# A change to a kernel

A Trainium2 kernel in raw Bass. Each change is traced through the code before it is run; then its result is given, and at the end why.

## The inputs

From the reference program:

~~~python
kernel_name = 'mk_conv_preact_d4_conv_nchw256_r4_baff97'
~~~

The reference program's inputs, by name, type and shape:

~~~text
x: float32 [32, 64, 28, 28]
L0_conv_fc1_w: float32 [16, 64]
L0_conv_fc2_w: float32 [256, 16]
L0_conv_fc2_b: float32 [256]
L0_conv_weight: float32 [4, 64, 64, 3, 3]
L1_conv_weight: float32 [64, 64, 3, 3]
L1_conv_w_scale: float32 [4]
L1_conv_ps_scale_p: float32 [4]
L1_conv_ps_scale_n: float32 [4]
L3_conv_w_proj: float32 [192, 64]
L3_conv_b_proj: float32 [192]
L3_conv_gn_w: float32 [64]
L3_conv_gn_b: float32 [64]
L3_conv_w_out: float32 [64, 64]
L3_conv_b_out: float32 [64]
~~~

## The kernel

This version passes the check below. Parts that the changes do not touch are left out, as marked.

~~~python
from contextlib import ExitStack
import numpy as np
import concourse.bass as bass
from concourse import mybir
B, C, H, W = 32, 64, 28, 28
T = H * W
NP = B // 2
HC = H // 2
CH = HC * W
BANK = 512
HID, KEXP = 16, 4
NG, GC = 4, 16
HP, WP = H + 2, W + 2
FLAT = HP * WP - 2
NH, DK = 4, 16
# ... lines 16 to 21 stand in the diff
F32, BF16, F16 = mybir.dt.float32, mybir.dt.bfloat16, mybir.dt.float16
ALU = mybir.AluOpType
ACT = mybir.ActivationFunctionType
AX = mybir.AxisListType
FIELDS = [
    ("ident", 128), ("pair_mean", 128), ("fold", 64), ("dct", TT),
    ("fc1", 2 * HID), ("fc2", KEXP * 128), ("fc2_b", KEXP),
    ("l1_sw", NG), ("l1_sps", NG), ("l1_sign", 1),
    ("wq", 128), ("wk", 128), ("wv", 128), ("bq", 1), ("bk", 1), ("bv", 128),
    ("gn_w", 1), ("gn_b", 1), ("w_out", C), ("b_out", 1),
# ... lines 32 to 41 left out
ROWS_HM, ROWS_L, ROWS_ALL = DK * 6, DK * 7, DK * 7 + 2
def build(nc, x_in, params, w0_in, w1_in, out):
    ctx = ExitStack()
    with ctx:
        def sb(name, shape, dt=F32):
            return ctx.enter_context(nc.sbuf_tensor(name, shape, dt))
        def sem(name):
            return ctx.enter_context(nc.semaphore(name))
        x = sb("x", [128, NP, T])
        par = sb("par", [128, PARAMS])
        def P(name, rows=128):
            return par[0:rows, AT[name][0]:AT[name][1]]
# ... lines 54 to 57 left out
        gmean = sb("gmean", [128, NP])
# ... lines 59 to 61 left out
        tot = sb("tot", [128, NP])
        root = sb("root", [128, NP])
        tmp = sb("tmp", [128, NP])
        mean1 = sb("mean1", [128, NP])
# ... lines 66 to 72 stand in the diff
            n = int(np.prod(shape[1:])) * mybir.dt.size(dt) // 4
            a = arena[0:shape[0], cut[0]:cut[0] + n]
            cut[0] += n
            assert cut[0] <= ARENA, cut[0]
            if dt is not F32:
                a = a.bitcast(dt)
            names = " ".join("abcde"[:len(shape) - 1])
            if len(shape) > 2:
                a = a.rearrange(f"p ({names}) -> p {names}", **dict(zip("abcde", shape[1:])))
            return a
        w0 = part([128, KEXP, C * 9])
        agg = part([128, C * 9])
        aggd = part([128, 9, 2, C])
        convw = [part([128, 9, 128]) for _ in range(2)]
        pad0 = [part([128, HP, WP]) for _ in range(2)]
# ... lines 88 to 107 left out
        capped = part([128, T], BF16)
        quant = [part([128, NG, T], BF16) for _ in range(4)]
        end1 = cut[0]
        cut[0] = 0
        xn2 = [part([128, T]) for _ in range(2)]
        x_t = [part([TT, NT, 128]) for _ in range(2)]
        row_dct = [part([128, T]) for _ in range(2)]
        row_t = [part([TT, NT, 128]) for _ in range(2)]
        end2 = cut[0]
        cut[0] = 0
        qs = [part([128, NH, T], BF16) for _ in range(4)]
        ks = [part([128, NH, T], BF16) for _ in range(4)]
        vs = [part([TT, NT, NH, 2 * DK]) for _ in range(4)]
        probs = [[part([TT, T]) for _ in range(NH)] for _ in range(2)]
        xs = part([128, T])
        q32 = part([128, T])
        k32 = part([128, T])
# ... lines 125 to 134 stand in the diff
        ps = ctx.enter_context(nc.psum_tensor("ps", [128, 8, BANK], F32))
        def two(bank, cols=CH, rows=slice(0, 128)):
            return ps[rows, bank:bank + 2, 0:cols]
        def halves(a):
            return a.rearrange("p (c n) -> p c n", c=2)
        def xp(p):
            return x[:, bass.ds(p, 1), :].rearrange("p a t -> p (a t)")
        def col(a, p):
            return a[:, bass.ds(p, 1)]
        def lin(f, s0, i, per):
            return f(s0) if i is None else i * (f(s0 + per) - f(s0)) + f(s0)
# ... lines 146 to 178 left out
        s_xs = sem("s_xs")
        s_pool = sem("s_pool")
        s_stack = [sem(f"s_stack{n}") for n in range(2)]
        s_mrow = sem("s_mrow")
        s_s = sem("s_s")
# ... lines 184 to 193 stand in the diff
                    for e in (nc.sync.engine, nc.gpsimd.engine, nc.vector.engine)}
        s_init = sem("s_init")
        block = ctx.enter_context(nc.Block())
        AHEAD = 6
        def has_qk(s):
            return s % 2 == 1 and (s + 3) // 2 < NP
        def has_v(s):
            return s % 2 == 0 and (s + 2) // 2 < NP
        def has_out(s):
# ... lines 203 to 209 stand in the diff
                if has_max(s, u):
                    yield u, "max"
                if u == U_MT and s + 1 < B:
                    yield u, "mt"
                if u == U_Q and has_qk(s):
                    yield u, "q"
                if u == U_K and has_qk(s):
                    yield u, "k"
                if u == U_V and has_v(s):
                    yield u, "v"
                if u == U_OUT and has_out(s):
                    yield u, "out"
        FIRST = ["q", "k", "v"] + ["max"] * NU + ["mt"] + ["q", "k"] + ["max"] * AHEAD
# ... lines 223 to 229 stand in the diff
            return 1 + sum(has_v(t) for t in range(s))
        def n_out(s):
# ... lines 232 to 238 stand in the diff
            for s in range(4):
                step(s, None)
            with eng.Fori(0, STEP_LOOP[1]) as i:
                for j in range(4):
                    step(4 + j, i)
            for s in range(B - 4, B):
                step(s, None)
        def pair_steps(step, eng):
            for p in range(4):
                step(p, None)
            with eng.Fori(0, PAIR_LOOP[1]) as i:
                for j in range(2):
                    step(4 + j, i)
            for p in (NP - 2, NP - 1):
                step(p, None)
        def at_pair(p, i):
            return p if i is None else 2 * i + p
        def wait_apart(eng, semaphore, value):
            eng.wait_ge(semaphore, value)
            if not isinstance(value, int):
                eng.sem_inc(s_passed[eng.engine], 1)
        @block.sync
        def _(sp):
            sp.dma_start(par[:, :], params).then_inc(s_par, 16)
            x_dram = x_in.rearrange("(n i) c h w -> (i c) n (h w)", i=2)
            out_dram = out.rearrange("(n i) c h w -> (i c) n (h w)", i=2)
            for q in range(4):
# ... lines 266 to 269 left out
                if q == 0:
                    sp.dma_start(w0[:, :, :].rearrange("p k n -> p (k n)"), w0_in).then_inc(s_par, 16)
            sp.dma_start(w1_raw.rearrange("p g y n -> p (g y n)"), w1_in).then_inc(s_w1, 16)
            def shift_step(p, i):
                wait_apart(sp, s_split, lin(lambda q: q + 1, p, i, 2))
                for im in range(2):
                    if p >= 1:
                        wait_apart(sp, s_psum1, lin(lambda q: 8 * (q - 1) + 4 * im + 4, p, i, 2))
                    for g in range(NG):
                        for k in range(2):
                            src = split1[im * C + g * GC:im * C + (g + 1) * GC, k, :]
                            over = bass.AP(src.tensor, src.offset, [list(src.ap)[0], [1, 3], [1, FLAT]])
                            sp.dma_start(shifted[im][k * 3 * GC:(k + 1) * 3 * GC, g, 0:FLAT],
                                         over).then_inc(s_shift[im], 16)
            pair_steps(shift_step, sp)
            def stack(im, s, i):
                to = (s + 3) % 4
                for h in range(NH):
                    r = im * C + h * DK
                    qp, kp = q_parts[r:r + DK, :, :], k_parts[r:r + DK, :, :]
                    for part in range(2):
                        rows = slice(part * 3 * DK, (part + 1) * 3 * DK)
                        sp.dma_start(qs[to][rows, h, :],
                                     qp[:, part:part + 1, :].to_broadcast([DK, 3, T])).then_inc(s_stack[im], 16)
                        sp.dma_start(ks[to][rows, h, :], kp[:, :, :]).then_inc(s_stack[im], 16)
# ... lines 295 to 305 stand in the diff
            minus_max(0, -1, None)
# ... lines 307 to 312 stand in the diff
                        wait_apart(sp, s_s, lin(lambda t: NU * t, s, i, 4))
                    stack(0, s, i)
                if has_v(s):
# ... lines 316 to 326 stand in the diff
            l3_steps(l3_dma, sp)
            sp.wait_ge(s_done, NP)
            sp.dma_start(out_dram[:, NP - 1, :], x[:, NP - 1, :]).then_inc(s_out, 16)
            sp.wait_ge(s_out, 16 * NP)
        @block.gpsimd
        def _(pool):
            def low(p, i):
                pool.wait_ge(s_hi, lin(lambda q: q + 1, p, i, 2))
                nc.gpsimd.tensor_tensor(
                    split1[:, 1, :].rearrange("p (y x) -> p y x", y=HP)[:, 1:1 + H, 1:1 + W],
                    xn1[:, :].rearrange("p (y x) -> p y x", y=H),
# ... lines 338 to 386 stand in the diff
            def roots(layer):
                act.wait_ge(s_var, layer + 1)
                nc.scalar.activation(root[:, :], tot[:, :], ACT.Sqrt).then_inc(s_root, 1)
            roots(0)
            act.wait_ge(s_l0v, 3)
            nc.scalar.activation(prob[:, :, :], logit[:, :, :], ACT.Exp).then_inc(s_l0s, 1)
            def l0(p, i):
# ... lines 394 to 396 left out
                nc.scalar.activation(convw[p % 2][:, :, :].rearrange("p (b t) n -> p b (t n)", b=3),
                                     ps[:, 0:3, 0:3 * 128], ACT.Copy).then_inc(s_convw, 1)
            pair_steps(l0, act)
            roots(1)
            def l1(p, i):
# ... lines 402 to 405 left out
                nc.scalar.activation(
                    split1[:, 0, :].rearrange("p (y x) -> p y x", y=HP)[:, 1:1 + H, 1:1 + W],
                    xn1[:, :].rearrange("p (y x) -> p y x", y=H), ACT.Copy).then_inc(s_hi, 1)
                if p >= 1:
                    quantise(p - 1, i)
            def quantise(p, i):
                for u in range(2 * NG):
# ... lines 413 to 415 left out
                    nc.scalar.activation(halves(rounded[u % 4]), two(2 * (u % 2)), ACT.Identity,
                                         bias=magic[:, 0:1], scale=ratio[:, u % NG:u % NG + 1]
# ... lines 418 to 422 left out
            def l2(p, i):
                for k, to in ((0, x_t), (2, row_t)):
                    act.wait_ge(s_t2, lin(lambda q: 4 * q + k + 1, p, i, 2))
                    for b, (t0, t1) in enumerate(((0, 4), (4, NT))):
                        nc.scalar.activation(
                            to[p % 2][:, t0:t1, :].rearrange("p t n -> p (t n)"),
                            ps[0:TT, 4 * (k // 2) + b, 0:(t1 - t0) * 128], ACT.Copy).then_inc(s_e2, 1)
# ... lines 430 to 435 stand in the diff
                    act.wait_ge(s_s, lin(lambda t: NU * t + u + 1, s, i, 4))
                    if s >= 1 or jt >= 2:
# ... lines 438 to 450 stand in the diff
                pe.wait_ge(s_stat, 2 * layer + 1)
                nc.tensor.matmul(ps[:, bank, 0:NP], P("pair_mean"), chan[:, :],
                                 start=True, stop=True).then_inc(s_gmean, 1)
                pe.wait_ge(s_stat, 2 * layer + 2)
                nc.tensor.matmul(ps[:, bank, NP:2 * NP], P("pair_mean"), tot[:, :],
# ... lines 456 to 459 left out
            nc.tensor.matmul(ps[0:2 * HID, 6, 0:NP], P("fc1"), pooled[:, :], start=True, stop=True).then_inc(s_l0t, 1)
            pe.wait_ge(s_l0v, 2)
            for k in range(KEXP):
                last = nc.tensor.matmul(ps[:, 5, k * NP:(k + 1) * NP],
                                        P("fc2", 2 * HID)[:, k * 128:(k + 1) * 128],
# ... lines 465 to 494 left out
            def l1_conv(p, i):
                for im in range(2):
                    pe.wait_ge(s_shift[im], lin(lambda q: 32 * NG * (q + 1), p, i, 2))
# ... lines 498 to 530 left out
            def l2(p, i):
# ... lines 532 to 542 left out
                for t in range(NT):
                    last = nc.tensor.matmul(ps[:, 2 + t // 4, (t % 4) * TT:(t % 4 + 1) * TT],
                                            x_t[q2][:, t, :], P("dct", TT), start=True, stop=True)
# ... lines 546 to 549 left out
                for t in range(NT):
                    last = nc.tensor.transpose(
                        ps[0:TT, 4 + t // 4, (t % 4) * 128:(t % 4 + 1) * 128],
                        row_dct[q2][:, t * TT:(t + 1) * TT], P("ident"))
# ... lines 554 to 557 left out
                for t in range(NT):
                    last = nc.tensor.matmul(ps[:, 6 + t // 4, (t % 4) * TT:(t % 4 + 1) * TT],
                                            row_t[q2][:, t, :], P("dct", TT), start=True, stop=True)
                last.then_inc(s_t2, 1)
# ... lines 562 to 677 stand in the diff
            chain = [0, 0, None]
            def link(ins, apart=False):
                chain[0] += 1
                ins.then_inc(s_dve, 1)
                n = chain[0]
                n = n if chain[2] is None else chain[2] * chain[1] + n
                if apart:
                    wait_apart(dve, s_dve, n)
                else:
                    dve.wait_ge(s_dve, n)
            def stats(p):
                for c in range(2):
                    last = v.bn_stats(bn[:, c, :], halves(xp(p))[:, c, :])
                link(last, apart=True)
                link(v.bn_aggr(mv_pair[:, :], bn[:, :, :].rearrange("p a b -> p (a b)")))
                link(v.tensor_scalar(mv[:, bass.ds(p, 1), :].rearrange("p a b -> p (a b)"), mv_pair[:, :],
                                     1.0, None, ALU.mult))
            def group_stats(layer, mean, var, gm, gr, bank=7):
# ... lines 696 to 700 left out
                v.tensor_tensor(tot[:, :], tot[:, :], var, ALU.add).then_inc(s_stat, 1)
                dve.wait_ge(s_gmean, 2 * layer + 2)
                v.tensor_scalar(tot[:, :], ps[:, bank, NP:2 * NP], EPS, None, ALU.add).then_inc(s_var, 1)
# ... lines 704 to 709 left out
            def normalise(to, p, like=None):
                src = xp(p) if like is None else like(xp(p))
                return v.tensor_scalar(to, src, col(gmean, p), col(grstd, p), ALU.subtract, ALU.mult)
            def looped(step, eng_range, links):
                first, rounds, size = eng_range
# ... lines 715 to 721 left out
            v.memset(aggd[:, :, :, :], 0.0).then_inc(s_init, 1)
            for b in pad0:
                last = v.memset(b[:, :, :], 0.0)
            last.then_inc(s_init, 1)
            dve.wait_ge(s_init, 2)
# ... lines 727 to 732 left out
            v.tensor_tensor(pooled[:, :], dev[:, :], grstd[:, :], ALU.mult).then_inc(s_l0v, 1)
            dve.wait_ge(s_l0t, 1)
            v.tensor_scalar(hid[:, :], ps[0:2 * HID, 6, 0:NP], 0.0, None, ALU.max).then_inc(s_l0v, 1)
# ... lines 736 to 741 left out
            v.tensor_tensor(logit[:, :, :], logit[:, :, :],
                            lmax[:, :].unsqueeze(2).to_broadcast([128, NP, KEXP]), ALU.subtract).then_inc(s_l0v, 1)
# ... lines 744 to 834 left out
            def add_sums(p, i):
                pr = at_pair(p, i)
                dve.wait_ge(s_sum, lin(lambda q: q + 1, p, i, 2))
                v.tensor_tensor(halves(xp(pr)), halves(xp(pr)), two(4 + 2 * (p % 2)), ALU.add).then_inc(s_sumx, 1)
# ... lines 839 to 853 left out
            def l2(p, i):
                pr = at_pair(p, i)
                dve.wait_ge(s_t2, lin(lambda q: 4 * q + 2, p, i, 2))
                for b, (t0, t1) in enumerate(((0, 4), (4, NT))):
                    v.tensor_copy(
                        row_dct[p % 2].rearrange("p (v y) -> p y v", y=H)[:, 4 * t0:4 * t1, :],
                        ps[:, 2 + b, 0:(t1 - t0) * TT].rearrange("p (y v) -> p y v", v=W)).then_inc(s_v2, 1)
# ... lines 861 to 863 left out
                for b, (t0, t1) in enumerate(((0, 4), (4, NT))):
                    xc = xp(pr).rearrange("p (k v) -> p v k", v=W)[:, 4 * t0:4 * t1, :]
                    v.tensor_tensor(xc, xc, ps[:, 6 + b, 0:(t1 - t0) * TT].rearrange("p (v k) -> p v k", k=H),
                                    ALU.add).then_inc(s_v2, 1)
# ... lines 868 to 875 left out
            group_stats(3, mv[:, :, 0], mv[:, :, 1], gmean, grstd)
            link(v.tensor_tensor(mean1[:, :], dev[:, :], grstd[:, :], ALU.mult))
            link(v.tensor_tensor(rstd1[:, :], grstd[:, :], grstd[:, :], ALU.mult))
            link(v.tensor_tensor(rstd1[:, :], rstd1[:, :], mv[:, :, 1], ALU.mult))
            group_stats(4, mean1[:, :], rstd1[:, :], shift3, scale3)
            link(v.tensor_scalar(scale3[:, :], scale3[:, :], P("gn_w"), None, ALU.mult))
# ... lines 882 to 988 stand in the diff
    def put(name, value, rows=slice(0, 128)):
        par[rows, AT[name][0]:AT[name][1]] = value
    def diag2(m):
# ... lines 992 to 995 left out
    put("ident", np.eye(128, dtype=f))
# ... lines 997 to 1002 left out
    put("dct", np.kron(np.eye(4, dtype=f), d.T), slice(0, TT))
    put("fc1", diag2(a["L0_conv_fc1_w"].T))
# ... lines 1005 to 1016 left out
    put("bq", np.tile(b[:, 0].reshape(C), 2)[:, None])
    put("bk", np.tile(b[:, 1].reshape(C), 2)[:, None])
    put("bv", np.broadcast_to(np.tile(b[:, 2].reshape(C), 2), (128, 128)))
# ... lines 1020 to 1024 left out
    put("b_out", np.tile(a["L3_conv_b_out"], 2)[:, None])
# ... lines 1026 to 1030 left out
def kernel(**inputs):
# ... lines 1032 to 1037 left out
    args = [nc.dram_tensor(n, v.shape, mybir.dt.from_np(v.dtype), kind="ExternalInput").ap()
            for n, v in arrays.items()]
    args.append(nc.dram_tensor("out", (B, C, H, W), F32, kind="ExternalOutput").ap())
# ... lines 1041 to 1043 left out
~~~

## The check

Each version is built for the chip and then run in the instruction-level simulator with its race detector on. The run must end, and the outputs must be finite and agree with the reference within bounds. A version can fail by a data race, a semaphore race, a deadlock, NaN or inf, wrong values, a read of memory that it has not written, or a refusal by the build. The simulator fills memory that was never written with NaN and refuses most reads of bytes that still belong to an earlier tile.

## Change 1, to the kernel above

~~~diff
--- before.py
+++ after.py
@@ -16,6 +16,7 @@
 TT = 4 * W
 NT = T // TT
 NU = NT * NH
+DEN_ROWS = 28
 EPS = 1e-5
 MAGIC = 1.5 * 2.0**23
 QN, QP, QW = -128.0, 127.0, 3.0
@@ -66,7 +67,7 @@
         rstd1 = sb("rstd1", [128, NP])
         scale3 = sb("scale3", [128, NP])
         shift3 = sb("shift3", [128, NP])
-        ARENA = 128 * 1024 // 4
+        ARENA = 134 * 1024 // 4
         arena = sb("arena", [128, ARENA])
         cut = [0]
         def part(shape, dt=F32):
@@ -125,10 +126,15 @@
         rest = part([128, T])
         q_parts = part([128, 3, T], BF16)
         k_parts = part([128, 3, T], BF16)
-        mx = [part([TT, NU]) for _ in range(2)]
+        mx = [part([TT, 2, NU]) for _ in range(2)]
+        unit_max = part([NU, TT])
         negm = part([NU, 2, TT], BF16)
         heads = [part([128, T]) for _ in range(2)]
+        den_packed = part([NH * DEN_ROWS, T // DEN_ROWS])
+        den_row = part([NH, T])
         den = part([128, T])
+        q_bias = part([128, 1])
+        half_b_out = part([128, 1])
         proj = part([128, T])
         gate = part([128, T])
         end3 = cut[0]
@@ -184,10 +190,13 @@
         s_exp = sem("s_exp")
         s_pv = sem("s_pv")
         s_acc = sem("s_acc")
+        s_packed = sem("s_packed")
+        s_recip = sem("s_recip")
+        s_row = sem("s_row")
+        s_den = sem("s_den")
         s_head = sem("s_head")
         s_m = sem("s_m")
         s_mf = sem("s_mf")
-        s_gexp = sem("s_gexp")
         s_gate = sem("s_gate")
         s_done = sem("s_done")
         s_passed = {e: sem(f"s_passed_{e}".replace(".", "_"))
@@ -203,7 +212,7 @@
             return s % 2 == 0 and s >= 2
         def has_max(s, v):
             return s + 1 + (v + AHEAD) // NU < B
-        U_Q, U_K, U_V, U_OUT, U_ACC = 2, 5, 5, 9, 3
+        U_Q, U_K, U_V, U_ACC, U_RECIP, U_OUT = 2, 5, 5, 3, 8, 19
         U_MT = NU - AHEAD - 1
         def others(s):
             for u in range(NU):
@@ -223,7 +232,7 @@
         def n_others(s):
             return len(FIRST) + sum(len(list(others(t))) for t in range(s))
         def taken(s, what):
-            return n_others(s) + [w for _, w in others(s)].index(what) + 1
+            return 2 * (n_others(s) + [w for _, w in others(s)].index(what) + 1)
         def n_qk(s):
             return 2 + sum(has_qk(t) for t in range(s))
         def n_v(s):
@@ -232,7 +241,7 @@
             return sum(has_out(t) for t in range(s))
         STACK_DMAS = 6 * NH
         def n_pool(s):
-            return 9 * n_qk(s) + n_out(s)
+            return 9 * n_qk(s) + 2 * n_out(s)
         STEP_LOOP = 4, B // 4 - 2, 4
         PAIR_LOOP = 4, NP // 2 - 3, 2
         def l3_steps(step, eng):
@@ -295,11 +304,11 @@
                     sp.dma_start(qs[to][ROWS_HM:ROWS_L, h, :], qp[:, 2, :]).then_inc(s_stack[im], 16)
                     sp.dma_start(ks[to][ROWS_HM:ROWS_L, h, :], kp[:, 0, :]).then_inc(s_stack[im], 16)
             def minus_max(n, s, i):
-                wait_apart(sp, s_mf, FIRST.index("mt") + 1 if s < 0 else lin(lambda t: taken(t, "mt"), s, i, 4))
+                wait_apart(sp, s_mf, 2 * (FIRST.index("mt") + 1) if s < 0 else lin(lambda t: taken(t, "mt"), s, i, 4))
                 for k in range(2):
                     sp.dma_start(qs[n % 4][ROWS_L + k:ROWS_L + k + 1, :, :].rearrange("p h t -> p (h t)"),
                                  negm[:, k, :]).then_inc(s_mrow, 16)
-            sp.wait_ge(s_init, 3)
+            sp.wait_ge(s_init, 4)
             sp.wait_ge(s_pool, 9)
             stack(0, -3, None)
             stack(1, -2, None)
@@ -307,6 +316,8 @@
             sp.wait_ge(s_pool, 18)
             stack(0, -1, None)
             def l3_dma(s, i):
+                if s + 1 < B:
+                    minus_max((s + 1) % 4, s, i)
                 if has_qk(s):
                     wait_apart(sp, s_pool, lin(lambda t: n_pool(t) + 9, s, i, 4))
                     if s >= 1:
@@ -316,11 +327,9 @@
                     if s >= 1:
                         wait_apart(sp, s_s, lin(lambda t: NU * t, s, i, 4))
                     stack(1, s, i)
-                if s + 1 < B:
-                    minus_max((s + 1) % 4, s, i)
-                if has_out(s):
-                    p = s // 2 - 1
-                    wait_apart(sp, s_done, lin(lambda t: t // 2, s, i, 4))
+                if s % 2 == 1 and s >= 3:
+                    p = (s - 3) // 2
+                    wait_apart(sp, s_done, lin(lambda t: (t - 1) // 2, s, i, 4))
                     pr = p if i is None else 2 * i + p
                     sp.dma_start(out_dram[:, bass.ds(pr, 1), :].rearrange("c n t -> c (n t)"),
                                  xp(pr)).then_inc(s_out, 16)
@@ -338,49 +347,81 @@
                     split1[:, 0, :].rearrange("p (y x) -> p y x", y=HP)[:, 1:1 + H, 1:1 + W],
                     ALU.subtract).then_inc(s_split, 1)
             pair_steps(low, pool)
-            def split(n0, k0, i, per, dma_done):
-                n = n0
+            def split(n, k0, dma_done, between=(lambda: None,) * 3):
                 for k, (full, to) in enumerate(((q32, q_parts), (k32, k_parts))):
                     wait_apart(pool, s_mf, k0(k))
                     if k == 0 and dma_done is not None:
                         for im in range(2):
                             wait_apart(pool, s_stack[im], dma_done)
                     nc.gpsimd.tensor_copy(to[:, 0, :], full[:, :]).then_inc(s_pool, 1)
-                    pool.wait_ge(s_pool, n(1))
+                    pool.wait_ge(s_pool, n(4 * k + 1))
                     nc.gpsimd.tensor_tensor(rest[:, :], full[:, :], to[:, 0, :], ALU.subtract).then_inc(s_pool, 1)
-                    wait_apart(pool, s_pool, n(2))
+                    if k == 0:
+                        between[0]()
+                    wait_apart(pool, s_pool, n(4 * k + 2))
                     nc.gpsimd.tensor_copy(to[:, 1, :], rest[:, :]).then_inc(s_pool, 1)
-                    pool.wait_ge(s_pool, n(3))
+                    pool.wait_ge(s_pool, n(4 * k + 3))
                     nc.gpsimd.tensor_tensor(to[:, 2, :], rest[:, :], to[:, 1, :], ALU.subtract).then_inc(s_pool, 1)
-                    pool.wait_ge(s_pool, n(4))
-                    n = (lambda f: lambda k: f(k + 4))(n)
+                    between[k + 1]()
+                    wait_apart(pool, s_pool, n(4 * k + 4))
             def add_xs(p):
                 nc.gpsimd.tensor_tensor(xp(p), xp(p), xs[:, :], ALU.add).then_inc(s_pool, 1)
             for p in range(2):
                 pool.wait_ge(s_xs, p + 1)
                 add_xs(p)
                 pool.wait_ge(s_pool, 9 * p + 1)
-                split(lambda k: 9 * p + 1 + k, lambda k: (FIRST.index("mt") + 1) * p + k + 1, None, 4,
+                split(lambda k: 9 * p + 1 + k, lambda k: 2 * ((FIRST.index("mt") + 1) * p + k + 1),
                       None if p == 0 else 16 * STACK_DMAS)
+            def spread(img, n):
+                wait_apart(pool, s_acc, n)
+                pool.dma_start(den_packed[:, :], heads[img % 2][DK:128:2 * DK, :]).then_inc(s_packed, 16)
+            def gather(n):
+                wait_apart(pool, s_recip, n)
+                pool.dma_start(den_row[:, :], den_packed[:, :]).then_inc(s_row, 16)
+            def fan_out(n16):
+                wait_apart(pool, s_row, n16)
+                src = den_row[:, :]
+                (row, _), (step, cols) = list(src.ap)
+                pool.dma_start(den[:, :], bass.AP(src.tensor, src.offset, [[row, NH], [0, 2 * DK], [step, cols]])
+                               ).then_inc(s_den, 16)
+            def divide(img, n16):
+                a = heads[img % 2][:, :]
+                pool.wait_ge(s_den, n16)
+                nc.gpsimd.tensor_tensor(a, a, den[:, :], ALU.mult).then_inc(s_head, 1)
             def l3_pool(s, i):
+                num = lin(lambda t: t, s, i, 4)
+                num16 = lin(lambda t: 16 * t, s, i, 4)
+                between = [lambda: spread(s - 1, num), lambda: gather(num), lambda: fan_out(num16)]
+                if s == 0:
+                    between = [lambda: None] * 3
                 if has_qk(s):
                     p = (s + 3) // 2
-                    pool.wait_ge(s_xs, lin(lambda t: n_qk(t) + 1, s, i, 4))
+                    wait_apart(pool, s_xs, lin(lambda t: n_qk(t) + 1, s, i, 4))
                     add_xs(p if i is None else 2 * i + p)
                     pool.wait_ge(s_pool, lin(lambda t: n_pool(t) + 1, s, i, 4))
                     split(lambda k: lin(lambda t: n_pool(t) + 1 + k, s, i, 4),
-                          lambda k: lin(lambda t: taken(t, "qk"[k]), s, i, 4), i, 4,
-                          lin(lambda t: 16 * STACK_DMAS * ((t + 3) // 2), s, i, 4))
+                          lambda k: lin(lambda t: taken(t, "qk"[k]), s, i, 4),
+                          lin(lambda t: 16 * STACK_DMAS * ((t + 3) // 2), s, i, 4), between)
+                else:
+                    for f in between:
+                        f()
+                if s >= 1:
+                    divide(s - 1, num16)
                 if has_out(s):
                     out_step(lambda k: lin(lambda t: n_pool(t) + k, s, i, 4),
                              lin(lambda t: t // 2, s, i, 4),
                              s // 2 - 1 if i is None else 2 * i + s // 2 - 1)
             def out_step(n, k, p):
-                pool.wait_ge(s_gate, k)
-                nc.gpsimd.tensor_tensor(proj[:, :], proj[:, :], gate[:, :], ALU.mult).then_inc(s_pool, 1)
-                pool.wait_ge(s_pool, n(1))
-                nc.gpsimd.tensor_tensor(xp(p), xp(p), proj[:, :], ALU.add).then_inc(s_done, 1)
+                wait_apart(pool, s_gate, k)
+                nc.gpsimd.tensor_tensor(xp(p), xp(p), proj[:, :], ALU.add).then_inc(s_pool, 1)
+                nc.gpsimd.tensor_tensor(gate[:, :], proj[:, :], gate[:, :], ALU.mult).then_inc(s_pool, 1)
+                wait_apart(pool, s_pool, n(2))
+                nc.gpsimd.tensor_tensor(xp(p), xp(p), gate[:, :], ALU.add).then_inc(s_done, 1)
             l3_steps(l3_pool, pool)
+            spread(B - 1, B)
+            gather(B)
+            fan_out(16 * B)
+            divide(B - 1, 16 * B)
             out_step(lambda k: n_pool(B) + k, NP, NP - 1)
         @block.scalar
         def _(act):
@@ -430,6 +471,28 @@
             pair_steps(l2, act)
             roots(3)
             roots(4)
+            def take_q(filled):
+                act.wait_ge(s_m, filled)
+                nc.scalar.activation(halves(q32), two(6), ACT.Identity, bias=q_bias[:, 0:1],
+                                     scale=DK**0.5).then_inc(s_mf, 2)
+            def take_k(filled):
+                act.wait_ge(s_m, filled)
+                nc.scalar.activation(halves(k32), two(6), ACT.Identity, bias=P("bk"), scale=1.0).then_inc(s_mf, 2)
+            def take_out(filled):
+                act.wait_ge(s_m, filled)
+                nc.scalar.activation(halves(proj), two(6), ACT.Identity, bias=half_b_out[:, 0:1],
+                                     scale=0.5).then_inc(s_mf, 2)
+                act.wait_ge(s_mf, filled)
+                nc.scalar.activation(gate[:, :], proj[:, :], ACT.Tanh).then_inc(s_gate, 1)
+            def take_heads(img, pv):
+                act.wait_ge(s_pv, pv)
+                nc.scalar.activation(halves(heads[img % 2]), two(4), ACT.Copy).then_inc(s_acc, 1)
+            act.wait_ge(s_init, 4)
+            take_q(2)
+            take_k(4)
+            act.wait_ge(s_pool, 9)
+            take_q(2 * FIRST.index("mt") + 4)
+            take_k(2 * FIRST.index("mt") + 6)
             def l3(s, i):
                 for u in range(NU):
                     jt, h = divmod(u, NH)
@@ -438,13 +501,21 @@
                         act.wait_ge(s_pv, lin(lambda t: NT * t + jt - 1, s, i, 4))
                     nc.scalar.activation(halves(probs[(s + jt) % 2][h]), two(2 * (u % 2), rows=slice(0, TT)),
                                          ACT.Exp).then_inc(s_exp, 1)
-                    if u == U_OUT + 5 and has_out(s):
-                        gate_exp(lin(lambda t: taken(t, "out"), s, i, 4))
-            def gate_exp(k):
-                act.wait_ge(s_mf, k)
-                nc.scalar.activation(gate[:, :], proj[:, :], ACT.Exp, scale=-1.0).then_inc(s_gexp, 1)
+                    if u == U_ACC and s >= 1:
+                        take_heads(s - 1, lin(lambda t: NT * t, s, i, 4))
+                    if u == U_Q and has_qk(s):
+                        act.wait_ge(s_pool, lin(n_pool, s, i, 4))
+                        take_q(lin(lambda t: taken(t, "q"), s, i, 4))
+                    if u == U_K and has_qk(s):
+                        take_k(lin(lambda t: taken(t, "k"), s, i, 4))
+                    if u == U_OUT and has_out(s):
+                        if s > 2:
+                            act.wait_ge(s_done, lin(lambda t: t // 2 - 1, s, i, 4))
+                        take_out(lin(lambda t: taken(t, "out"), s, i, 4))
             l3_steps(l3, act)
-            gate_exp(n_others(B) + 1)
+            take_heads(B - 1, NT * B)
+            act.wait_ge(s_done, NP - 1)
+            take_out(2 * n_others(B) + 2)
         @block.tensor
         def _(pe):
             def group_stats(layer, bank=7):
@@ -562,116 +633,124 @@
             pair_steps(l2, pe)
             group_stats(3)
             group_stats(4)
-            def free_banks(n):
-                pe.wait_ge(s_mf, n)
-            def max_unit(img, v):
+            def free_banks(what, before, n):
+                early = what == "max" and before in ("max", "v", "mt")
+                return n - 1 if early else n, n
+            def max_unit(img, v, free, between=lambda: None):
                 h, it = divmod(v, NT)
                 for c in range(2):
-                    last = nc.tensor.matmul(ps[0:TT, 6 + c, 0:CH], qs[img % 4][0:ROWS_L, h, it * TT:(it + 1) * TT],
-                                            ks[img % 4][0:ROWS_L, h, c * CH:(c + 1) * CH], start=True, stop=True)
-                last.then_inc(s_m, 1)
-            def max_t(img):
-                nc.tensor.transpose(ps[0:NU, 6, 0:TT], mx[img % 2][:, :], P("ident", TT)[:, 0:TT]).then_inc(s_m, 1)
-            def qk_product(name):
+                    pe.wait_ge(s_mf, free[c])
+                    nc.tensor.matmul(ps[0:TT, 6 + c, 0:CH], qs[img % 4][0:ROWS_L, h, it * TT:(it + 1) * TT],
+                                     ks[img % 4][0:ROWS_L, h, c * CH:(c + 1) * CH], start=True, stop=True
+                                     ).then_inc(s_m, 1)
+                    if c == 0:
+                        between()
+            def max_t(img, free):
+                pe.wait_ge(s_mf, free[0])
                 for c in range(2):
-                    last = nc.tensor.matmul(ps[:, 6 + c, 0:CH], P(name), xs[:, c * CH:(c + 1) * CH],
-                                            start=True, stop=True)
-                last.then_inc(s_m, 1)
-            def v_product():
-                for t in range(NT):
-                    last = nc.tensor.matmul(ps[0:TT, 6 + t // 4, (t % 4) * 128:(t % 4 + 1) * 128],
-                                            xs[:, t * TT:(t + 1) * TT], P("wv"), start=True, stop=True)
-                last.then_inc(s_m, 1)
-            def out_product():
+                    nc.tensor.transpose(ps[0:NU, 6 + c, 0:TT], mx[img % 2][:, c, :],
+                                        P("ident", TT)[:, 0:TT]).then_inc(s_m, 1)
+            def qk_product(name, free):
+                if free[0] is not None:
+                    pe.wait_ge(s_mf, free[0])
+                for c in range(2):
+                    nc.tensor.matmul(ps[:, 6 + c, 0:CH], P(name), xs[:, c * CH:(c + 1) * CH],
+                                     start=True, stop=True).then_inc(s_m, 1)
+            def v_product(free):
+                pe.wait_ge(s_mf, free[0])
+                for b, (t0, t1) in enumerate(((0, 4), (4, NT))):
+                    for t in range(t0, t1):
+                        last = nc.tensor.matmul(ps[0:TT, 6 + b, (t - t0) * 128:(t - t0 + 1) * 128],
+                                                xs[:, t * TT:(t + 1) * TT], P("wv"), start=True, stop=True)
+                    last.then_inc(s_m, 1)
+            def out_product(free):
+                pe.wait_ge(s_mf, free[0])
                 for c in range(2):
                     for im in range(2):
                         last = nc.tensor.matmul(ps[im * C:(im + 1) * C, 6 + c, 0:CH], P("w_out"),
                                                 heads[im][:, c * CH:(c + 1) * CH], start=True, stop=True)
-                last.then_inc(s_m, 1)
-            def weigh(s, jt):
-                for c in range(2):
-                    for h in range(NH):
-                        last = nc.tensor.matmul(ps[32 * h:32 * h + 32, 4 + c, 0:CH], vs[s % 4][:, jt, h, :],
-                                                probs[(s + jt) % 2][h][:, c * CH:(c + 1) * CH],
-                                                start=(jt == 0), stop=(jt == NT - 1),
-                                                tile_position=(0, 32 * h))
-                last.then_inc(s_pv, 1)
-            n = 0
+                    last.then_inc(s_m, 1)
+            def scores(s, u, c):
+                jt, h = divmod(u, NH)
+                return nc.tensor.matmul(
+                    ps[0:TT, 2 * (u % 2) + c, 0:CH], ks[s % 4][0:ROWS_ALL, h, jt * TT:(jt + 1) * TT],
+                    qs[s % 4][0:ROWS_ALL, h, c * CH:(c + 1) * CH], start=True, stop=True)
+            def weigh(s, jt, c):
+                for h in range(NH):
+                    last = nc.tensor.matmul(ps[32 * h:32 * h + 32, 4 + c, 0:CH], vs[s % 4][:, jt, h, :],
+                                            probs[(s + jt) % 2][h][:, c * CH:(c + 1) * CH],
+                                            start=(jt == 0), stop=(jt == NT - 1),
+                                            tile_position=(0, 32 * h))
+                if c == 1:
+                    last.then_inc(s_pv, 1)
+            def first(k, f, *args):
+                f(*args, free_banks(FIRST[k], FIRST[k - 1], 2 * k))
             pe.wait_ge(s_xs, 1)
-            for name in ("wq", "wk"):
-                if n:
-                    free_banks(n)
-                qk_product(name)
-                n += 1
-            free_banks(n)
-            v_product()
-            n += 1
+            k_mt = FIRST.index("mt")
+            qk_product("wq", [None])
+            first(1, qk_product, "wk")
+            first(2, v_product)
             pe.wait_ge(s_stack[0], 16 * STACK_DMAS)
             for v in range(NU):
-                free_banks(n)
-                max_unit(0, v)
-                n += 1
-            free_banks(n)
-            max_t(0)
-            n += 1
+                first(3 + v, max_unit, 0, v)
+            first(k_mt, max_t, 0)
             pe.wait_ge(s_xs, 2)
-            for name in ("wq", "wk"):
-                free_banks(n)
-                qk_product(name)
-                n += 1
+            first(k_mt + 1, qk_product, "wq")
+            first(k_mt + 2, qk_product, "wk")
             pe.wait_ge(s_stack[1], 16 * STACK_DMAS)
             for v in range(AHEAD):
-                free_banks(n)
-                max_unit(1, v)
-                n += 1
+                first(k_mt + 3 + v, max_unit, 1, v)
             def l3(s, i):
+                todo = list(others(s))
+                kinds = [w for _, w in todo]
+                before = [list(others(s - 1))[-1][1] if s else FIRST[-1]] + kinds if s + 1 < B else kinds
+                def weigh_now(u):
+                    jt, h = divmod(u, NH)
+                    if h % 2 == 0 or (jt == 0 and s == 0):
+                        return
+                    if jt == 0:
+                        weigh(s - 1, NT - 1, h // 2)
+                    else:
+                        if u == NH + 1 and s >= 1:
+                            pe.wait_ge(s_acc, lin(lambda t: t, s, i, 4))
+                        weigh(s, jt - 1, h // 2)
                 n = 0
-                todo = list(others(s))
                 for u in range(NU):
-                    jt, h = divmod(u, NH)
                     if u == 0:
                         pe.wait_ge(s_mrow, lin(lambda t: 32 * (t + 1), s, i, 4))
                     if s > 0 or u >= 2:
                         pe.wait_ge(s_exp, lin(lambda t: NU * t + u - 1, s, i, 4))
-                    for c in range(2):
-                        last = nc.tensor.matmul(
-                            ps[0:TT, 2 * (u % 2) + c, 0:CH], ks[s % 4][0:ROWS_ALL, h, jt * TT:(jt + 1) * TT],
-                            qs[s % 4][0:ROWS_ALL, h, c * CH:(c + 1) * CH], start=True, stop=True)
-                    last.then_inc(s_s, 1)
-                    if h == 2:
-                        if jt >= 1:
-                            if jt == 1 and s >= 1:
-                                pe.wait_ge(s_acc, lin(lambda t: t, s, i, 4))
-                            pe.wait_ge(s_exp, lin(lambda t: NU * t + NH * jt, s, i, 4))
-                            weigh(s, jt - 1)
-                        elif s >= 1:
-                            pe.wait_ge(s_exp, lin(lambda t: NU * t, s, i, 4))
-                            weigh(s - 1, NT - 1)
+                    scores(s, u, 0)
+                    if not has_max(s, u):
+                        scores(s, u, 1).then_inc(s_s, 1)
+                        weigh_now(u)
                     for what in [w for at, w in todo if at == u]:
-                        free_banks(lin(lambda t: n_others(t) + n, s, i, 4))
+                        free = [lin(lambda t, f=f: 2 * n_others(t) + f, s, i, 4)
+                                for f in free_banks(what, before[n], 2 * n)]
                         if what == "max":
                             img, v = s + 1 + (u + AHEAD) // NU, (u + AHEAD) % NU
                             if v == 0:
                                 pe.wait_ge(s_stack[s % 2], lin(lambda t: 16 * STACK_DMAS * ((t + 2) // 2 + 1), s, i, 4))
-                            max_unit(img, v)
+                            max_unit(img, v, free, lambda: weigh_now(u))
+                            scores(s, u, 1).then_inc(s_s, 1)
                         elif what == "mt":
-                            max_t(s + 1)
+                            max_t(s + 1, free)
                         elif what in "qk":
                             if what == "q":
                                 pe.wait_ge(s_xs, lin(lambda t: n_qk(t) + 1, s, i, 4))
-                            qk_product("w" + what)
+                            qk_product("w" + what, free)
                         elif what == "v":
-                            v_product()
+                            v_product(free)
                         else:
                             pe.wait_ge(s_head, lin(lambda t: t, s, i, 4))
-                            out_product()
+                            out_product(free)
                         n += 1
             l3_steps(l3, pe)
             pe.wait_ge(s_exp, NU * B)
-            weigh(B - 1, NT - 1)
+            for c in range(2):
+                weigh(B - 1, NT - 1, c)
             pe.wait_ge(s_head, B)
-            free_banks(n_others(B))
-            out_product()
+            out_product([2 * n_others(B)])
         @block.vector
         def _(dve):
             v = nc.vector
@@ -882,107 +961,82 @@
             link(v.tensor_tensor(shift3[:, :], shift3[:, :], scale3[:, :], ALU.mult))
             link(v.tensor_scalar(shift3[:, :], shift3[:, :], -1.0, P("gn_b"), ALU.mult, ALU.add))
             link(v.tensor_tensor(scale3[:, :], scale3[:, :], grstd[:, :], ALU.mult))
+            link(v.tensor_tensor(tot[:, :], gmean[:, :], scale3[:, :], ALU.mult))
+            link(v.tensor_tensor(shift3[:, :], shift3[:, :], tot[:, :], ALU.subtract))
+            v.tensor_scalar(q_bias[:, :], P("bq"), DK**0.5, None, ALU.mult)
+            v.tensor_scalar(half_b_out[:, :], P("b_out"), 0.5, None, ALU.mult).then_inc(s_init, 1)
             for k in ks:
                 v.memset(k[96:128, :, :], 1.0)
             for a in vs:
                 last = v.memset(a[:, :, :, :], 1.0)
             last.then_inc(s_init, 1)
-            def tokens(p, k):
-                dve.wait_ge(s_init, 3)
-                link(v.tensor_scalar(xs[:, :], xp(p), col(gmean, p), col(scale3, p), ALU.subtract, ALU.mult))
-                v.tensor_scalar(xs[:, :], xs[:, :], col(shift3, p), None, ALU.add).then_inc(s_xs, 1)
-            def take_max(img, u, n):
-                v.tensor_reduce(mx[img % 2][:, u:u + 1], two(6, rows=slice(0, TT)), AX.XY, ALU.max).then_inc(s_mf, 1)
+            dve.wait_ge(s_init, 4)
+            def tokens(p):
+                v.tensor_scalar(xs[:, :], xp(p), col(scale3, p), col(shift3, p), ALU.mult, ALU.add).then_inc(s_xs, 1)
+            def take_max(img, u, filled):
+                for c in range(2):
+                    dve.wait_ge(s_m, filled(c + 1))
+                    v.tensor_reduce(mx[img % 2][:, c, u:u + 1], ps[0:TT, 6 + c, 0:CH], AX.X,
+                                    ALU.max).then_inc(s_mf, 1)
             def take_mt():
-                m = ps[0:NU, 6, 0:TT]
-                link(v.tensor_scalar(negm[:, 0, :], m, -1.0, None, ALU.mult))
-                v.scalar_tensor_tensor(negm[:, 1, :], m, -1.0, negm[:, 0, :], ALU.mult,
-                                       ALU.subtract).then_inc(s_mf, 1)
-            def take_q():
-                v.tensor_scalar(halves(q32), two(6), P("bq"), DK**0.5, ALU.add, ALU.mult).then_inc(s_mf, 1)
-            def take_k():
-                v.tensor_scalar(halves(k32), two(6), P("bk"), None, ALU.add).then_inc(s_mf, 1)
+                link(v.tensor_copy(unit_max[:, :], ps[0:NU, 6, 0:TT]))
+                link(v.tensor_tensor(unit_max[:, :], unit_max[:, :], ps[0:NU, 7, 0:TT], ALU.max))
+                link(v.tensor_scalar(negm[:, 0, :], unit_max[:, :], -1.0, None, ALU.mult))
+                v.scalar_tensor_tensor(negm[:, 1, :], unit_max[:, :], -1.0, negm[:, 0, :], ALU.mult,
+                                       ALU.subtract).then_inc(s_mf, 2)
             def take_v(a, b):
-                for im, to in enumerate((a, b)):
-                    bias = P("bv", TT)[:, im * C:(im + 1) * C].rearrange("p (h d) -> p h d", h=NH)
-                    for t in range(NT):
-                        last = v.tensor_tensor(
-                            to[:, t, :, 0:DK],
-                            ps[0:TT, 6 + t // 4, (t % 4) * 128 + im * C:(t % 4) * 128 + (im + 1) * C].rearrange(
-                                "p (h d) -> p h d", h=NH), bias, ALU.add)
-                last.then_inc(s_mf, 1)
-            def take_out():
-                v.tensor_scalar(halves(proj), two(6), P("b_out"), None, ALU.add).then_inc(s_mf, 1)
-            def sigmoid(k):
-                dve.wait_ge(s_gexp, k)
-                link(v.tensor_scalar(gate[:, :], gate[:, :], 1.0, None, ALU.add))
-                v.reciprocal(gate[:, :], gate[:, :]).then_inc(s_gate, 1)
-            def take_heads(img, pv, acc):
-                dve.wait_ge(s_pv, pv)
-                a = heads[img % 2]
-                v.tensor_copy(halves(a), two(4)).then_inc(s_acc, 1)
-                wait_apart(dve, s_acc, acc)
-                link(v.stream_shuffle(den[:, :], a[:, :], [DK + d % DK for d in range(2 * DK)]))
-                link(v.reciprocal(den[:, :], den[:, :]))
-                v.tensor_tensor(a[:, :], a[:, :], den[:, :], ALU.mult).then_inc(s_head, 1)
-            n = 0
-            tokens(0, 0)
-            for k, what in enumerate(FIRST):
-                if k == FIRST.index("mt") + 1:
-                    dve.wait_ge(s_pool, 1)
-                    dve.wait_ge(s_m, FIRST.index("v") + 1)
-                    tokens(1, 1)
-                n += 1
-                if what == "q" and k > 0:
-                    dve.wait_ge(s_pool, 9)
-                dve.wait_ge(s_m, n)
-                if what == "max":
-                    j = k - 3 if k < FIRST.index("mt") else k - 3 - NU - 3
-                    take_max(0 if k < FIRST.index("mt") else 1, j, n)
-                else:
-                    {"q": take_q, "k": take_k, "mt": take_mt, "v": lambda: take_v(vs[0], vs[1])}[what]()
+                for k, (t0, t1) in enumerate(((0, 4), (4, NT))):
+                    for im, to in enumerate((a, b)):
+                        bias = P("bv", TT)[:, im * C:(im + 1) * C].rearrange("p (h d) -> p h d", h=NH)
+                        src = ps[0:TT, 6 + k, 0:(t1 - t0) * 128].rearrange("p (t i h d) -> p i t h d", i=2, h=NH, d=DK)
+                        last = v.tensor_tensor(to[:, t0:t1, :, 0:DK], src[:, im],
+                                               bias.unsqueeze(1).to_broadcast([TT, t1 - t0, NH, DK]), ALU.add)
+                last.then_inc(s_mf, 2)
+            def reciprocals(n16):
+                dve.wait_ge(s_packed, n16)
+                v.reciprocal(den_packed[:, :], den_packed[:, :]).then_inc(s_recip, 1)
+            k_mt = FIRST.index("mt")
+            tokens(0)
+            dve.wait_ge(s_m, 6)
+            take_v(vs[0], vs[1])
+            for u in range(NU):
+                take_max(0, u, lambda c: 2 * (3 + u) + c)
+            dve.wait_ge(s_pool, 1)
+            tokens(1)
+            dve.wait_ge(s_m, 2 * k_mt + 2)
+            take_mt()
+            for u in range(AHEAD):
+                take_max(1, u, lambda c: 2 * (k_mt + 3 + u) + c)
             def l3(s, i):
                 todo = list(others(s))
                 n = 0
                 for u in range(NU):
                     if u == 0 and has_qk(s):
                         dve.wait_ge(s_pool, lin(lambda t: n_pool(t), s, i, 4))
-                        dve.wait_ge(s_m, lin(lambda t: n_others(t), s, i, 4))
+                        dve.wait_ge(s_m, lin(lambda t: 2 * n_others(t), s, i, 4))
                         p = (s + 3) // 2
-                        tokens(p if i is None else 2 * i + p, None)
+                        tokens(p if i is None else 2 * i + p)
                     for what in [w for at, w in todo if at == u]:
+                        filled = lambda c, n=n: lin(lambda t: 2 * (n_others(t) + n) + c, s, i, 4)
                         n += 1
-                        dve.wait_ge(s_m, lin(lambda t: n_others(t) + n, s, i, 4))
                         if what == "max":
-                            take_max(s + 1 + (u + AHEAD) // NU, (u + AHEAD) % NU, n)
+                            take_max(s + 1 + (u + AHEAD) // NU, (u + AHEAD) % NU, filled)
                         elif what == "mt":
+                            dve.wait_ge(s_m, filled(2))
                             dve.wait_ge(s_mrow, lin(lambda t: 32 * (t + 1), s, i, 4))
                             take_mt()
-                        elif what == "q":
-                            take_q()
-                        elif what == "k":
-                            take_k()
                         elif what == "v":
+                            dve.wait_ge(s_m, filled(2))
                             take_v(vs[(s + 2) % 4], vs[(s + 3) % 4])
-                        else:
-                            if s > 2:
-                                dve.wait_ge(s_done, lin(lambda t: t // 2 - 1, s, i, 4))
-                            take_out()
-                    if u == U_ACC and s >= 1:
-                        take_heads(s - 1, lin(lambda t: NT * t, s, i, 4), lin(lambda t: t, s, i, 4))
-                    if u == U_OUT + 7 and has_out(s):
-                        sigmoid(lin(lambda t: t // 2, s, i, 4))
+                    if u == U_RECIP and s >= 1:
+                        reciprocals(lin(lambda t: 16 * t, s, i, 4))
             for s in range(4):
                 l3(s, None)
             looped(l3, STEP_LOOP, LINKS3)
             for s in range(B - 4, B):
                 l3(s, None)
-            take_heads(B - 1, NT * B, B)
-            dve.wait_ge(s_m, n_others(B) + 1)
-            dve.wait_ge(s_done, NP - 1)
-            take_out()
-            sigmoid(NP)
-LINKS3 = 4 * 1 + 4 * 2 + 2 * 1 + 2 * 1
+            reciprocals(16 * B)
+LINKS3 = 4 * 3
 def pack(a):
     f = np.float32
     par = np.zeros((128, PARAMS), f)
~~~

### Trace

1. The hunks, in order.
 - `DEN_ROWS` is added and the arena grows from 128 to 134 KiB.
 - `mx` gains a bank axis; `unit_max`, `den_packed`, `den_row`, `q_bias`, `half_b_out` are new.
 - Semaphores `s_packed`, `s_recip`, `s_row`, `s_den` are new and `s_gexp` goes. `U_RECIP` is 8, `U_OUT` is 19.
 - `taken` doubles; `n_pool` counts 2 per out.
 - SP: `minus_max` moves first, the out DMA moves to odd steps, and `s_init` is 4.
 - Pool: denominator DMAs, divide, and a new `out_step`.
 - ACT: takes q, k, out and heads.
 - PE: per-bank `s_m`, early bank reuse, and halves of scores and weigh interleaved.
 - DVE: fused tokens, per-bank max, batched v, small reciprocal, `LINKS3 = 4 * 3`.

2. Space. Phase 3 per partition: qs, ks and probs are 25088 each (75264); vs 14336; xs, q32, k32 and rest 12544; the bf16 parts 9408; mx, unit_max and negm 448 each; heads 6272; den_packed 112; den_row and den 6272; two scalars 8; proj and gate 6272. The sum is 131832 bytes. The limit is 137216, so the assert holds. Arena plus `x` (50176) is 187392 of about 212992, leaving about 25 KB for `par` and small tensors, some of whose declarations are omitted.

3. Counts of `s_m` and `s_mf`. Every kind gives two `s_m`: max and mt one per bank, q and k one per half, v one per bank, out one per half. Every kind gives two `s_mf`: max 1+1, the others `then_inc(s_mf, 2)`. `taken` and the first-phase constants match: with k_mt = 31, the second q is item 33, and `2 * FIRST.index("mt") + 4` is 66. It closes.

4. Can an early max write a bank still being read? `early` holds after max, v or mt. After max, n-1 is reached by the bank 6 reduce and n by the bank 7 reduce. After v or mt the two arrive together, so n-1 means both. After q, k or out both waits use n. Since the next kind always waits for n, ACT and DVE increments cannot overtake each other. It closes.

5. PE halves. At u=5, `weigh_now` starts image s, with `s_acc >= s` waited on first. `take_heads(s-1)` runs on ACT after the exp at u=3 and waits for `s_pv >= 7s`. That count arrives from weigh(s-1, 6, 1), up to step 30 inside the u=3 max unit, before `scores(s, 3, 1)`, and at step 31 right after it with no wait between, so there is no cycle. At u=4jt+1 the score wait is `28s + 4jt`, exactly the four exps that weigh(s, jt-1) needs. Exp's reuse wait `7s + jt - 1` is met by u=4jt-1. It closes.

6. At step 30 max ends at u=21, followed by mt; for u of 22 and up, score half 1 is issued directly. Step 31 has an empty list, so the short `before` is never indexed.

7. Does moving `minus_max` first starve the stacks? At step s SP waits for mt at u=21, then stacks image s+3. That image is first read at step s+1, u=22. Pool's split at step 3 wants three stacks per image side: image 0 at -3, -1, 1; image 1 at -2, 0, 2. All precede it. The out DMA at s=3 sends p=0 after `s_done >= 1`; s=31 sends p=14, and the tail p=15. It closes.

8. Pool counts. A pair gives 1 + 8 = 9 increments and `split` indexes 4k+1 to 4k+4. `out_step` adds two and waits for n(2) before its second write to xp. ACT's `take_q` waits for `n_pool(s)` before overwriting q32, and k32 is covered by the same wait. The arithmetic is z/2 + z/2·tanh(z/2), with 0.5 in both the scale and `half_b_out`, so it is z·sigmoid(z). `q_bias` is 4·bq with scale 4, also equal.

9. Denominators. Rows 16, 48, 80 and 112 of heads hold the ones-columns' sums; 4×784 equals 112×28 equals 3136. `fan_out` repeats each row 32 times to 128 rows. Unequal shapes of equal count already occur in the `over` DMA. The chain is `s_acc` → spread → `s_packed` → DVE → `s_recip` → gather → `s_row` → fan_out → `s_den` → divide. Each DMA semaphore has one DMA in flight and waits for a full multiple of 16, as the Trainium skill's DMA page demands. Reciprocal waits at u=8 depend on nothing later in the step than the u=3 events, so the PE wait on `s_head` at u=19 can be met.

10. Reuse. `den_packed` is rewritten after `fan_out` waited for the gather; `den_row` after divide waited for `s_den`. What of `den`? After an even step, PE waits for `s_head >= s`, ACT then makes `s_gate`, and Pool waits for it in `out_step`: ordered. After an odd step, divide(s-1) is Pool's last instruction; the next step's `fan_out` waits for `s_acc`, `s_recip` and `s_row`, none of which descends from that `s_head` increment. Only Pool queue order separates a Pool read of `den` from a Pool-issued DMA that writes it.

11. How weak is that? The Trainium skill's GPSIMD page says consecutive Pool instructions are no barrier between cores. In between stand a spread, a DVE reciprocal and a gather, each waited on, so in time the divide is finished long before. Whether the detector accepts queue order here is not settled by the printed lines. Removed DVE code rewrote `den` after a DVE read at the same odd-to-even crossing, but there a wait on `s_acc`, given by a later DVE instruction than that read, stood before the rewrite. This stays a possible data race.

12. Heads. Step 3 overwrites heads[0] after ACT's step-2 `take_out` waited for the out product; step 4 does the same for heads[1]. Closed.

13. DVE. `take_mt` reads one PSUM operand per instruction and has three links per step, twelve per four steps, matching `LINKS3`. `tokens` waits for `s_pool` and `2*n_others` before rewriting xs. `unit_max` is rewritten only after later `s_m` waits that descend from its `s_mf`. `take_v` splits 128 as i2·h4·d16, and the broadcast bias agrees. `s_init` reaches 4 after q_bias, half_b_out and the vs memset. Exp and Tanh share one table set.

14. Weighing. Counts, banks, space and liveness all close. The riskiest access is `fan_out`'s write of `den` after an odd step, closed in time by the gather wait `wait_apart(pool, s_row, n16)` but not by a semaphore from divide. A pass is the likelier forecast; a data race there is the main alternative.

Verdict before the run: it passes the check (chance of passing: 66 in 100).

### Result

The version failed with a data race.

~~~text
RaceCondition: Single-core race (core 0)
WRITE(arena) without proper synchronization with prior op READ(arena) which is Pool instruction #52, but this WRITE is only synchronized with Pool instructions through #50. The current op is SDMA packets on SWDGE queue 0 (qPoolDynamic) engines 4,5,6,7 (#5 on engine 0).
Prior Instruction I-772 :  PL TensorTensor wait:S[s_den]>=16 out=[dt.float32@arena_set+28224:[[34304, 128], [1, 784]]] in=[dt.float32@arena_set+28224:[[34304, 128], [1, 784]], dt.float32@arena_set+30604:[[34304, 128], [1, 784]]] op=AluOpType.mult  update:S[s_head]++1
Current Instruction I-778 :  PL DMACopy wait:S[s_row]>=32 out=[dt.float32@arena_set+30604:[[34304, 128], [1, 1], [1, 784]]] in=[dt.float32@arena_set+29820:[[34304, 4], [0, 32], [1, 784]]] queue=qPoolDynamic mode=Copy oob_is_err=True cce_op=AluOpType.bypass single_packet=False ant_dge_precooked=False  update:S[s_den]+=16
~~~

## Trying a fix

Step 10 found this. Pool #52, I-772, is divide(0) reading `den` at arena offset 30604; I-778 is fan_out(1) in step 2, behind `s_row` at 32, ordered only through #50. Before each rewrite, `fan_out` must wait on the `s_head` count of the preceding divide.

~~~diff
--- before.py
+++ after.py
@@ -379,5 +379,7 @@
                 wait_apart(pool, s_recip, n)
                 pool.dma_start(den_row[:, :], den_packed[:, :]).then_inc(s_row, 16)
-            def fan_out(n16):
+            def fan_out(img, divided, n16):
+                if img >= 1:
+                    wait_apart(pool, s_head, divided)
                 wait_apart(pool, s_row, n16)
                 src = den_row[:, :]
@@ -392,5 +394,6 @@
                 num = lin(lambda t: t, s, i, 4)
                 num16 = lin(lambda t: 16 * t, s, i, 4)
-                between = [lambda: spread(s - 1, num), lambda: gather(num), lambda: fan_out(num16)]
+                divided = lin(lambda t: t - 1, s, i, 4)
+                between = [lambda: spread(s - 1, num), lambda: gather(num), lambda: fan_out(s - 1, divided, num16)]
                 if s == 0:
                     between = [lambda: None] * 3
@@ -421,5 +424,5 @@
             spread(B - 1, B)
             gather(B)
-            fan_out(16 * B)
+            fan_out(B - 1, B - 1, 16 * B)
             divide(B - 1, 16 * B)
             out_step(lambda k: n_pool(B) + k, NP, NP - 1)
~~~

At step s the divides of images 0 to s-2 have given s-1 increments of `s_head`, all issued earlier on Pool, so the wait cannot deadlock and orders the last read of `den`. The tail waits for B-1. Later `s_head` increments follow the wait. No space changes. The remaining risk is another ordering fault beyond step 2, or the extra register-held wait inside the loop; both look small. Chance of passing: 85 in 100.

The patched version passed the check.

The pass confirms that a wait on `s_head` in `fan_out` cures the fault for the whole simulated kernel, the tail included; the patched version was not run on a chip. After an even step the wait repeats an order that `out_step` already gives. What is given up is an overlap: `fan_out` can no longer be issued while the preceding divide is still running. The tail's hunk was not tested alone.

## Why change 1 failed

The rule: a Pool instruction's completion gates what waits on its semaphore and does not hold back the next Pool instruction, as the Trainium skill's GPSIMD page states, and the check applies it to a DMA issued from Pool too. Before the change, `den` was both written and read by DVE instructions, and a wait on `s_acc` stood between one image's read of it and the next image's rewrite.

Chip harm is unclear (not run): two DMA round trips and a reciprocal lie between, which makes it unlikely that `divide` reads the next image's reciprocals, but that is timing and no guarantee.

The trace in hindsight. Steps 10 and 11 reached the exact pair, and step 10 named the crossing correctly: "Only Pool queue order separates a Pool read of `den` from a Pool-issued DMA". Step 11 then left it open whether the detector accepts queue order.

The false step is step 14's forecast of a pass, which leans on "closed in time by the gather wait" although the same sentence admits that no semaphore from divide closes it. `wait_apart(pool, s_row, n16)` proves that the gather landed; it says nothing of `divide`. Step 11's "finished long before" is a duration argument where a semaphore path was required.

The page cited in step 11 already denies that queue order stands for completion. The code shows the contrast: `out_step` waits on `s_pool` between its own dependent Pool instructions, and an even step passes through `s_head`, `s_gate` and back to Pool, while an odd step does not.

The space sum of 131832 bytes recounts correctly, and the message's offset 28224 for `heads` agrees with it.

To carry over. When a buffer is read by a Pool compute instruction and rewritten by a DMA issued from Pool, find an explicit drain of Pool between the two, or a semaphore path to the DMA from that read's own increment, or from the increment of a later Pool compute instruction that completes after it, for every course of steps that leads to the rewrite. Without such a drain, waits on other instructions issued in between supply the order only if they descend from such an increment.
